# Router logits taken from the unnormalised rows with a mean-centred router weight, and the expert loop unrolled by four

A Trainium2 kernel in raw Bass, reviewed for correctness before it was run.

## The reference

~~~python
import numpy as np
import jax
import jax.numpy as jnp
def _softmax(x, axis=-1):
    return jax.nn.softmax(x, axis=axis)
def _gelu(x):
    return jax.nn.gelu(x, approximate=True)
def _silu(x):
    return jax.nn.silu(x)
def _sigmoid(x):
    return jax.nn.sigmoid(x)
def _layernorm(x, axis=-1, eps=1e-05):
    m = jnp.mean(x, axis=axis, keepdims=True)
    v = jnp.var(x, axis=axis, keepdims=True)
    return (x - m) / jnp.sqrt(v + eps)
def _scatter_add(tgt, idx, src, axis=0):
    return tgt.at[idx].add(src)
def _segment_sum(src, seg, n):
    return jax.ops.segment_sum(src, seg, n)
kernel_name = 'mk_gps_d1_gnn_r32_f3f986'
def setup_inputs(seed: int=0):
    np.random.seed(seed)
    _w = jnp.asarray
    def _rec_inputs():
        import jax
        import jax.numpy as jnp
        _gk = jax.random.key(seed)
        x = -0.0002117 + 1 * jax.random.normal(jax.random.fold_in(_gk, 1), (3125, 256), jnp.float32)
        _s = jax.random.randint(jax.random.fold_in(_gk, 2), (25000,), 0, 3125, jnp.int32)
        _d = jax.random.randint(jax.random.fold_in(_gk, 3), (25000,), 0, 3125, jnp.int32)
        _loop = jnp.arange(3125, dtype=jnp.int32)
        src = jnp.concatenate([_s, _d, _loop])
        dst = jnp.concatenate([_d, _s, _loop])
        _o = jnp.argsort(dst, stable=True)
        src = src[_o]
        dst = dst[_o]
        edge_weight = jax.random.uniform(jax.random.fold_in(_gk, 12), (53125,), jnp.float32, 0.0, 1)
        return (x, src, dst, edge_weight)
    x, src, dst, edge_weight = _rec_inputs()
    def _L0_gnn_setup():
        import jax, jax.numpy as jnp
        import numpy as np
        N_NODES = 3125
        N_EDGES = 100000
        N_IN = 256
        N_OUT = 256
        key = jax.random.key(seed)
        k1, k2, k3, k4, k5 = jax.random.split(key, 5)
        x = jax.random.normal(k1, (N_NODES, N_IN), dtype=jnp.float32)
        W = jax.random.normal(k2, (N_IN, N_OUT), dtype=jnp.float32) * (1.0 / np.sqrt(N_IN))
        edge_row = jax.random.randint(k3, (N_EDGES,), 0, N_NODES, dtype=jnp.int32)
        edge_col = jax.random.randint(k4, (N_EDGES,), 0, N_NODES, dtype=jnp.int32)
        edge_val = jax.random.uniform(k5, (N_EDGES,), dtype=jnp.float32)
        return {'x': x, 'W': W, 'edge_row': edge_row, 'edge_col': edge_col, 'edge_val': edge_val}
    _L0_gnn_all = _L0_gnn_setup()
    _L0_gnn_in = {k: v for k, v in _L0_gnn_all.items() if k in ('W',)}
    del _L0_gnn_all
    def _L0_mix_setup():
        import jax, jax.numpy as jnp
        import numpy as np
        HEADS = 8
        DIM_HEAD = 32
        SCALE = DIM_HEAD ** (-0.5)
        EPS = 1e-05
        def _layernorm_gamma(x, gamma):
            mu = jnp.mean(x, axis=-1, keepdims=True)
            var = jnp.var(x, axis=-1, keepdims=True)
            return (x - mu) * jax.lax.rsqrt(var + EPS) * gamma
        key = jax.random.key(seed)
        k1, k2, k3 = jax.random.split(key, 3)
        B, N, D = (8, 512, 256)
        hidden = HEADS * DIM_HEAD
        x = jax.random.normal(k1, (B, N, D), dtype=jnp.float32)
        Wqkv = jax.random.normal(k2, (D, 3 * hidden), dtype=jnp.float32) * D ** (-0.5)
        Wout = jax.random.normal(k3, (hidden, D), dtype=jnp.float32) * hidden ** (-0.5)
        gamma = jnp.ones((D,), dtype=jnp.float32)
        return {'x': x, 'Wqkv': Wqkv, 'Wout': Wout, 'gamma': gamma}
    _L0_mix_all = _L0_mix_setup()
    _L0_mix_in = {k: v for k, v in _L0_mix_all.items() if k in ('Wqkv', 'Wout', 'gamma')}
    del _L0_mix_all
    def _L0_ffn_setup():
        import jax, jax.numpy as jnp
        import numpy as np
        N_EXPERTS = 8
        TOP_K = 2
        key = jax.random.key(seed)
        ks = jax.random.split(key, 5)
        B, T, C, E, H = (8, 64, 256, 8, 682)
        scale = 1.0 / np.sqrt(C)
        return {'x': jax.random.normal(ks[0], (B, T, C), dtype=jnp.float32), 'router_w': jax.random.normal(ks[1], (E, C), dtype=jnp.float32) * scale, 'w1': jax.random.normal(ks[2], (E, H, C), dtype=jnp.float32) * scale, 'w2': jax.random.normal(ks[3], (E, C, H), dtype=jnp.float32) * (1.0 / np.sqrt(H)), 'w3': jax.random.normal(ks[4], (E, H, C), dtype=jnp.float32) * scale}
    _L0_ffn_all = _L0_ffn_setup()
    _L0_ffn_in = {k: v for k, v in _L0_ffn_all.items() if k in ('router_w', 'w1', 'w2', 'w3')}
    del _L0_ffn_all
    return {'x': x, 'src': src, 'dst': dst, 'edge_weight': edge_weight, 'L0_gnn_W': _L0_gnn_in['W'], 'L0_mix_Wqkv': _L0_mix_in['Wqkv'], 'L0_mix_Wout': _L0_mix_in['Wout'], 'L0_mix_gamma': _L0_mix_in['gamma'], 'L0_ffn_router_w': _L0_ffn_in['router_w'], 'L0_ffn_w1': _L0_ffn_in['w1'], 'L0_ffn_w2': _L0_ffn_in['w2'], 'L0_ffn_w3': _L0_ffn_in['w3']}
def reference(x, src, dst, edge_weight, L0_gnn_W, L0_mix_Wqkv, L0_mix_Wout, L0_mix_gamma, L0_ffn_router_w, L0_ffn_w1, L0_ffn_w2, L0_ffn_w3):
    import jax
    import jax.numpy as jnp
    def _L0_gnn_ref(x, W, edge_row, edge_col, edge_val):
        import jax, jax.numpy as jnp
        import numpy as np
        N_NODES = 3125
        N_EDGES = 100000
        N_IN = 256
        N_OUT = 256
        support = jnp.matmul(x, W)
        msgs = support[edge_col] * edge_val[:, None]
        out = jax.ops.segment_sum(msgs, edge_row, num_segments=N_NODES)
        return out
    def _L0_mix_ref(x, Wqkv, Wout, gamma):
        import jax, jax.numpy as jnp
        import numpy as np
        HEADS = 8
        DIM_HEAD = 32
        SCALE = DIM_HEAD ** (-0.5)
        EPS = 1e-05
        def _layernorm_gamma(x, gamma):
            mu = jnp.mean(x, axis=-1, keepdims=True)
            var = jnp.var(x, axis=-1, keepdims=True)
            return (x - mu) * jax.lax.rsqrt(var + EPS) * gamma
        B, N, D = x.shape
        qkv = x @ Wqkv
        q, k, v = jnp.split(qkv, 3, axis=-1)
        def to_heads(t):
            return t.reshape(B, N, HEADS, DIM_HEAD).transpose(0, 2, 1, 3)
        q, k, v = map(to_heads, (q, k, v))
        q = jax.nn.softmax(q, axis=-1) * SCALE
        k = jax.nn.softmax(k, axis=2)
        context = jnp.einsum('bhnd,bhne->bhde', k, v)
        out = jnp.einsum('bhde,bhnd->bhne', context, q)
        out = out.transpose(0, 2, 1, 3).reshape(B, N, HEADS * DIM_HEAD)
        out = out @ Wout
        return _layernorm_gamma(out, gamma)
    def _L0_ffn_ref(x, router_w, w1, w2, w3):
        import jax, jax.numpy as jnp
        import numpy as np
        N_EXPERTS = 8
        TOP_K = 2
        B, T, C = x.shape
        flat = x.reshape(-1, C)
        logits = flat @ router_w.T
        probs = jax.nn.softmax(logits, axis=-1)
        topk_probs, topk_idx = jax.lax.top_k(probs, TOP_K)
        topk_probs = topk_probs / (jnp.sum(topk_probs, axis=-1, keepdims=True) + 1e-09)
        onehot = jax.nn.one_hot(topk_idx, N_EXPERTS, dtype=flat.dtype)
        gates = jnp.einsum('nk,nke->ne', topk_probs, onehot)
        h1 = jnp.einsum('nc,ehc->neh', flat, w1)
        h3 = jnp.einsum('nc,ehc->neh', flat, w3)
        h = jax.nn.silu(h1) * h3
        y = jnp.einsum('neh,ech->nec', h, w2)
        out = jnp.einsum('ne,nec->nc', gates, y)
        return out.reshape(B, T, C)
    xn = _layernorm(x, axis=-1)
    x = x + _L0_gnn_ref(xn, L0_gnn_W, src, dst, edge_weight) + _L0_mix_ref(xn[None], L0_mix_Wqkv, L0_mix_Wout, L0_mix_gamma)[0]
    x = x + _L0_ffn_ref(_layernorm(x, axis=-1)[None], L0_ffn_router_w, L0_ffn_w1, L0_ffn_w2, L0_ffn_w3)[0]
    return x
_drawn_inputs = setup_inputs
def setup_inputs(seed=0):
    import zlib
    import numpy as np
    out = dict(_drawn_inputs(seed))
    spreads = {'L0_mix_gamma': (1.0, 0.2)}
    factors = {}
    for name, (base, spread) in spreads.items():
        noise = np.random.default_rng([zlib.crc32(name.encode()), seed]).standard_normal(out[name].shape)
        drawn = base * np.exp(spread * noise) if base else spread * noise
        out[name] = jnp.asarray(drawn.astype(out[name].dtype))
    for name, factor in factors.items():
        out[name] = (out[name] * factor).astype(out[name].dtype)
    return out
~~~

## The kernel before

This version passed the check below.

Parts that the change does not touch are left out, as marked.

~~~python
import concourse.bass as bass
from concourse import mybir
from contextlib import ExitStack, contextmanager
def gps_layer_program(nc, x, src, dst, edge_weight, w_gnn, w_qkv, w_out, gamma, w_router, w_up, w_down,
                      x_out, support_table, edge_table, norm_table):
    f32, i32, u8 = mybir.dt.float32, mybir.dt.int32, mybir.dt.uint8
    f32r = mybir.dt.float32r
    f16, bf16 = mybir.dt.float16, mybir.dt.bfloat16
    ALU, ACT, AX = mybir.AluOpType, mybir.ActivationFunctionType, mybir.AxisListType
    L = 128
    N, D = x.shape
    T = 25
    P = N // T
    E = src.shape[0]
    C = E // P
    DC = D // L
    HEADS, DH = 8, 32
    HPC = L // DH
    XP = w_router.shape[1]
    H = w_up.shape[3] // 2
    HB = H // 2
    HC = -(-H // L)
    HL = H - (HC - 1) * L
    EPS = 1e-05
    SCALE = DH ** -0.5
    ROUND = 1.5 * 2.0 ** 23
    GU = 8
    GTURNS = -(-((E + T * (L - 1)) // L) // GU)
    NCH = GTURNS * GU
    NBLK = (2 * N + XP * (L - 1)) // L
    SA, SB_ = 13, 12
    SU = SA + SB_
    HK = 5
    NB = HK
    PEC = T * HK
    STURNS = (C - PEC) // SU
    SFIRST = 4
    LOW = 2048.0
    ROW = 128
    QK = 4
    GB = 5
# ... lines 42 to 44 left out
    with ctx:
        def sb(name, shape, dt=f32):
            return ctx.enter_context(nc.sbuf_tensor(name, shape, dt))
        def sem(name):
            return ctx.enter_context(nc.semaphore(name))
        state_place = -(-nc.sbuf_base // 32) * 32
        state = sb("state", [L, 2 * T * D])
        acc = state[0:P, 0:T * D].rearrange("p (t d) -> p t d", d=D)
        norm_all = state[:, T * D:2 * T * D]
        norm = norm_all[0:P, :].rearrange("p (t d) -> p t d", d=D)
        gbuf = norm_all[:, 0:GU * D].rearrange("p (k n) -> p k n", k=GU)
        onehot = norm_all[:, GU * D:GU * (D + P)].rearrange("p (k n) -> p k n", k=GU)
        accf = state[0:P, 0:T * D]
        normf = norm_all[0:P, :]
        ident = sb("ident", [L, L])
        upper = sb("upper", [P, P])
        ones = sb("ones", [P, L])
        lane_row = sb("lane_row", [L, L])
        lane_no = lane_row[:, 0:P]
        chunk_tile = sb("chunk_tile", [1, NCH], i32)
        block_expert = sb("block_expert", [1, NBLK], i32)
        small = sb("small", [L, 960])
        WUP, WDN = XP * DC * 2 * H, XP * HC * D
        arena_place = -(-nc.sbuf_base // 32) * 32
        arena = sb("arena", [L, WUP + WDN])
        wup = arena[:, 0:WUP]
        wdn = nc.alloc_sbuf_tensor_at("wdn", [L, WDN], f32, offset=arena_place + 4 * WUP)
        wdn_high = nc.alloc_sbuf_tensor_at("wdn_high", [L, WDN], f32r, offset=state_place)
        wdn_low = nc.alloc_sbuf_tensor_at("wdn_low", [L, WDN], f32r, offset=arena_place + 4 * WUP)
        at = [0]
        def carve(cols, rows=L):
            a = at[0]
            at[0] += cols
            assert at[0] <= WUP + WDN
            return arena[0:rows, a:a + cols]
        src_i, dst_i = carve(C, P).bitcast(i32), carve(C, P).bitcast(i32)
# ... lines 81 to 86 left out
        MW = C // 4 + 1
# ... lines 88 to 103 left out
        Q = carve(T * D, P)
        K = carve(T * D, P)
        V = carve(T * DC * (L + 1), P)
# ... lines 107 to 113 left out
        WORK = -(-(DC * L + 2 * H + 2 * D) // 8) * 8 + 2 * HC * L
# ... lines 115 to 119 left out
        edge_target = work[:, NCH * 4:NCH * 5]
        def hot_buffers(place, at, cols, dt):
            return place[0:P, at:at + NB * cols // 2].bitcast(dt).rearrange("p (k q) -> p k q", q=cols)
        assert NB * 5 * L // 2 <= NCH * 5 and NB * (L + NCH) // 2 <= T * MW
# ... lines 124 to 134 left out
        X = [state[:, WDN + k * D:WDN + (k + 1) * D] for k in range(2)]
        assert WDN + 2 * D <= 2 * T * D
        XT = wcarve(DC * L).rearrange("p (c n) -> p c n", c=DC)
        silu = wcarve(H).rearrange("p (a n) -> p a n", a=2)
        G = wcarve(H)
        GT_high, GT_low = (nc.alloc_sbuf_tensor_at(name, [L, HC, L], f32r, offset=work_place + 4 * (WORK - n * HC * L))
                           for name, n in (("GT_high", 2), ("GT_low", 1)))
        Y = [wcarve(D), wcarve(D)]
# ... lines 143 to 153 left out
        tile_no = s_carve(T)
        count = s_carve(T, P)
        first_slot = s_carve(T, P)
        blocks = s_carve(T)
# ... lines 158 to 161 left out
        spread = s_carve(T, P)
        rstd = s_carve(T, P)
        qmax = s_carve(HEADS, P)
        qsum = s_carve(HEADS, P)
        qrec = s_carve(HEADS, P)
        kneg = s_carve(DC)
        krec = s_carve(DC)
        wr_sb = s_carve(DC * XP).rearrange("p (c n) -> p c n", c=DC)
        gate = s_carve(2 * T, P).rearrange("p (k t) -> p k t", k=2)
        node_no = s_carve(T, P)
# ... lines 172 to 176 left out
        block_dest = s_carve(NBLK).bitcast(i32)
        block_gate = s_carve(NBLK)
        block_node = s_carve(NBLK)
        block_empty = s_carve(NBLK)
        TX = T * XP
        rw = work[0:P, 0:7 * TX + 4 * T]
        def r3(n):
            return rw[:, n * TX:(n + 1) * TX].rearrange("p (t e) -> p t e", e=XP)
        PT = 9
        probs, key, first, second, both, cum, place = (r3(n) for n in range(7))
        r1 = [rw[:, 7 * TX + n * T:7 * TX + (n + 1) * T] for n in range(4)]
        keys = [key, both]
        pair_slot = rw[:, 7 * TX:7 * TX + 2 * T].rearrange("p (k t) -> p k t", k=2)
        pair_block = rw[:, 7 * TX + 2 * T:7 * TX + 4 * T].rearrange("p (k t) -> p k t", k=2)
        RP = 2
        rxT = work[:, 7 * TX + 4 * T:7 * TX + 4 * T + 2 * RP * DC * P].rearrange("p (k c n) -> p k c n", k=2, n=P)
        lane_hot = [norm_all[0:P, 0:T * L].rearrange("p (t q) -> p t q", q=L),
                    norm_all[0:P, T * L:2 * T * L].rearrange("p (t q) -> p t q", q=L)]
        block_hot = [accf[:, k * T * 2 * NBLK:(k + 1) * T * 2 * NBLK].rearrange("p (t f j) -> p t f j", f=2, j=NBLK)
                     for k in range(2)]
        pair_tiles = [slice(t0, min(t0 + PT, T)) for t0 in range(0, T, PT)]
        expert_rev = sb("expert_rev", [P, XP])
        ps = ctx.enter_context(nc.psum_tensor("ps", [L, 8, 512], f32))
        s_edges = sem("s_edges")
        s_x = sem("s_x")
# ... lines 202 to 211 left out
        count_ready = sem("count_ready")
        base_ready = sem("base_ready")
        slots_ready = sem("slots_ready")
        rec_weights_ready = sem("rec_weights_ready")
# ... lines 216 to 221 left out
        scattered = [sem("scattered0"), sem("scattered1")]
        var_ready = sem("var_ready")
        std_ready = sem("std_ready")
        xn_ready = sem("xn_ready")
# ... lines 226 to 246 left out
        qT_ready = sem("qT_ready")
        mix_psum = sem("mix_psum")
        mix_copied = sem("mix_copied")
        gidx_ready = sem("gidx_ready")
        gidx_staged = sem("gidx_staged")
        map_ready = sem("map_ready")
        map_step = sem("map_step")
        gathered = [sem(f"gathered{k}") for k in range(GU)]
        onehot_ready = sem("onehot_ready")
        chunk_summed = sem("chunk_summed")
        chunk_added = sem("chunk_added")
        norm_ready = sem("norm_ready")
        rT_psum = sem("rT_psum")
        rT_ready = sem("rT_ready")
        logits_ready = sem("logits_ready")
        pair_count_ready = sem("pair_count_ready")
        pair_base_ready = sem("pair_base_ready")
        expert_map_ready = sem("expert_map_ready")
        x1_ready = sem("x1_ready")
        x1_out = sem("x1_out")
        norm_out = sem("norm_out")
        pair_blocks_hot = sem("pair_blocks_hot")
        pair_lanes_hot = sem("pair_lanes_hot")
        pair_values_hot = sem("pair_values_hot")
        pairs_placed = sem("pairs_placed")
# ... lines 272 to 290 left out
        class Steps:
            def __init__(self, eng, s):
                self.eng, self.s, self.n = eng, s, 0
            def mark(self, ins):
                ins.then_inc(self.s, 1)
                self.n = self.n + 1
                return self.n
            def wait(self, but=0):
                self.eng.wait_ge(self.s, self.n - but)
            def link(self, ins):
                self.mark(ins)
                self.wait()
            def link_apart(self, ins):
                self.link(ins)
# ... lines 305 to 318 left out
        SPLIT = P // 16 * 16
        def split_wdn(eng, experts):
            for e in experts:
                at = slice(e * HC * D, (e + 1) * HC * D)
                eng.wait_ge(wdn_rounded, e + 1)
                eng.tensor_tensor(wdn_low[:, at], wdn[:, at], wdn_high[:, at], ALU.subtract).then_inc(wdn_split, 1)
        @block.sync
        def _(sp):
# ... lines 327 to 335 left out
            sp.dma_start(wout_sb, w_out.rearrange("(c p) n -> p c n", p=L)).then_inc(s_w, 16)
            sp.dma_start(wr_sb, w_router.rearrange("(c p) n -> p c n", p=L)).then_inc(s_w, 16)
            sp.dma_start(gamma_sb, gamma).then_inc(s_w, 16)
            sp.wait_ge(zeros_ready, 1)
# ... lines 340 to 349 left out
            for e in range(XP):
# ... lines 351 to 359 left out
                piece += 1
            sp.wait_ge(x1_ready, 1)
            sp.dma_start(out_rows[0:SPLIT], accf[0:SPLIT]).then_inc(x1_out, 16)
            sp.dma_start(out_rows[SPLIT:P], accf[SPLIT:P]).then_inc(x1_out, 16)
            for g in range(T // GB):
                sp.wait_ge(norm_ready, GB * (g + 1))
                cols = slice(g * GB * D, (g + 1) * GB * D)
                sp.dma_start(norm_rows[0:SPLIT, cols], normf[0:SPLIT, cols]).then_inc(norm_out, 16)
# ... lines 368 to 370 left out
        def _(pool):
# ... lines 372 to 375 left out
            steps.mark(pool.memset(ident[:], 0.0))
            steps.wait()
            pool.affine_select(out=upper[:], in_=upper[:], compare_op=ALU.is_gt, fill=0.0, base=0,
                               pattern=[[1, P]], channel_multiplier=-1).then_inc(s_const, 1)
            pool.affine_select(out=ident[:], in_=ident[:], compare_op=ALU.not_equal, fill=1.0, base=0,
                               pattern=[[-1, L]], channel_multiplier=1).then_inc(s_const, 1)
            pool.memset(ones[:], 1.0).then_inc(s_const, 1)
            pool.iota(chunk_no, [[1, NCH]], base=0, channel_multiplier=0,
                      allow_small_or_imprecise_dtypes=True).then_inc(s_const, 1)
# ... lines 385 to 398 left out
            def scatter_half(i, h, first):
# ... lines 400 to 403 left out
                steps.mark(pool.tensor_copy(stage_rec[h][:], rec[:, bass.ds((i * SU + at0) * 2, n * 2)]))
                steps.wait()
                apart(pool)
                for c in range(n):
# ... lines 408 to 476 left out
        def _(act):
# ... lines 478 to 482 left out
            act.sem_inc(proj_free_act, 2)
            act.wait_ge(var_ready, 1)
            act.activation(rstd, rstd, ACT.Sqrt).then_inc(std_ready, 1)
            def tile_T(bank):
                return ps[:, bank, 0:DC * P].rearrange("p (c n) -> p c n", c=DC)
# ... lines 488 to 504 left out
            copy_T(0, 0)
            with act.Fori(0, T // 2) as i:
                projections(2 * i, 0, True)
                projections(2 * i + 1, 1, True)
            projections(T - 1, 0, False)
            act.wait_ge(kshift_psum, 1)
            copy(kshift, ps[0:P, 1, 0:D]).then_inc(kshift_ready, 1)
            with act.Fori(0, T // GB) as g:
                for r in range(GB):
                    t = g * GB + r
                    act.wait_ge(k_shifted, t + 1)
                    act.activation(K[:, bass.ds(t * D, D)], K[:, bass.ds(t * D, D)], ACT.Exp).then_inc(k_exped, 1)
            def mixed(t, k):
                act.wait_ge(mix_psum, t + 1)
                act.activation(K[:, bass.ds(t * D, D)], ps[0:P, 3 * k + 1, 0:D], ACT.Copy).then_inc(mix_copied, 1)
            with act.Fori(0, T // 2) as i:
                mixed(2 * i, 0)
                mixed(2 * i + 1, 1)
            mixed(T - 1, 0)
            act.wait_ge(var_ready, 2)
            act.activation(rstd, rstd, ACT.Sqrt).then_inc(std_ready, 1)
            act.wait_ge(gidx_ready, 1)
            with act.Fori(0, GTURNS) as i:
                for h in range(2):
                    act.wait_ge(chunk_summed, i * GU + GU // 2 * (h + 1))
                    apart(act)
                    copy(stage_gidx[h][:], gidx[:, bass.ds(i * GU + GU // 2 * h, GU // 2)]).then_inc(gidx_staged, 1)
            act.wait_ge(var_ready, 3)
            act.activation(rstd, rstd, ACT.Sqrt).then_inc(std_ready, 1)
            def router_copy(g, k, tiles):
                act.wait_ge(rT_psum, g + 1)
                n = tiles * DC
                copy(rxT[:, k, 0:n, :], ps[:, 4 + k, 0:n * P].rearrange("p (c n) -> p c n", n=P)).then_inc(rT_ready, 1)
            with act.Fori(0, T // (2 * RP)) as i:
                router_copy(2 * i, 0, RP)
                router_copy(2 * i + 1, 1, RP)
            router_copy(T // RP, 0, T % RP)
            act.wait_ge(var_ready, 4)
            act.activation(probs, probs, ACT.Exp).then_inc(std_ready, 1)
            def xt_copy(j):
                act.wait_ge(xt_psum, j + 1)
                copy(XT, ps[:, 4, 0:DC * L].rearrange("p (c n) -> p c n", c=DC)).then_inc(xt_ready, 1)
            def do_silu(j):
                act.wait_ge(h_ready, j + 1)
                act.activation(silu, ps[:, 0:2, 0:HB], ACT.Silu).then_inc(silu_ready, 1)
            def round_wdn(experts):
                for e in experts:
                    at = slice(e * HC * D, (e + 1) * HC * D)
                    copy(wdn_high[:, at], wdn[:, at]).then_inc(wdn_rounded, 1)
            def gt_copy(j):
                act.wait_ge(gT_psum, j + 1)
# ... lines 556 to 564 left out
            gt_copy(0)
            with act.Fori(1, NBLK - 1) as j:
                do_silu(j)
                xt_copy(j + 1)
# ... lines 569 to 571 left out
        @block.tensor
        def _(pe):
            def bucket_map(turn, nb, blocks_n, reached, b0, b1):
                pe.matmul(ps[0:nb, b0, 0:1], count[:, 0:nb], ones[0:P, 0:1], start=True, stop=True).then_inc(map_step, 1)
                pe.wait_ge(map_ready, 2 * turn + 1)
                pe.matmul(ps[0:nb, b1, 0:1], upper[0:nb, 0:nb], small_map[0:nb, 0:1], start=True, stop=True)\
                  .then_inc(map_step, 1)
                pe.wait_ge(map_ready, 2 * turn + 2)
                pe.matmul(ps[0:1, b0, 0:blocks_n], ones[0:nb, 0:1], reached, start=True, stop=True).then_inc(map_step, 1)
            pe.wait_ge(s_const, 10)
            pe.wait_ge(count_ready, 1)
            pe.matmul(ps[0:P, 3, 0:T], upper[:], count, start=True, stop=True)
            pe.matmul(ps[:, 3, 32:32 + T], ones[:], count, start=True, stop=True).then_inc(base_ready, 1)
            def transpose_rows(bank, rows):
                for c in range(DC):
                    mm = pe.transpose(ps[:, bank, c * P:(c + 1) * P], rows[:, c * L:(c + 1) * L], ident[0:P, 0:P])
                return mm
            pe.sem_inc(xnT_psum, 2)
            pe.wait_ge(s_w, 16 * 6)
            def transpose_x(t, k):
                pe.wait_ge(xn_ready, t + 1)
                transpose_rows(3 * k, row_in[k]).then_inc(xnT_psum, 1)
            def project(t, k, more):
                if more:
                    transpose_x(t + 1, 1 - k)
# ... lines 597 to 644 left out
            for c in range(DC):
                mm = pe.transpose(ps[:, 0, c * L:(c + 1) * L], context_sb[:, c, :], ident[:])
            mm.then_inc(ctx_ready, 1)
            pe.wait_ge(ctxT_ready, 1)
# ... lines 649 to 656 left out
                    transpose_q(t + 1, 1 - k)
                pe.wait_ge(qT_ready, t + 1)
                for c in range(DC):
                    mm = pe.matmul(ps[0:P, 3 * k + 1, 0:D], row_T[k][:, c, :], mix_w[:, c, :],
                                   start=(c == 0), stop=(c == DC - 1))
                mm.then_inc(mix_psum, 1)
            pe.wait_ge(q_ready, T)
            transpose_q(0, 0)
            for t in range(T):
                if t >= 2:
                    pe.wait_ge(mix_copied, t - 1)
                mix(t, t % 2, t + 1 < T)
            bucket_map(0, T, NCH, chunk_reached, 2, 5)
            pe.sem_inc(chunk_summed, GU)
            with pe.Fori(0, GTURNS) as i:
                for k in range(GU):
                    pe.wait_ge(onehot_ready, i * GU + k + 1)
                    pe.wait_ge(gathered[k], 16 * (i + 1))
                    pe.wait_ge(chunk_added, i * GU + k + 1)
                    pe.matmul(ps[0:P, k % QK, 0:D], onehot[:, k, :], gbuf[:, k, :], start=True, stop=True)\
                        .then_inc(chunk_summed, 1)
            def tiles_of(g):
                return range(g * RP, min((g + 1) * RP, T))
            def transpose_x1(g):
                for t in tiles_of(g):
                    pe.wait_ge(norm_ready, t + 1)
                    for c in range(DC):
                        at = ((t % RP) * DC + c) * P
                        mm = pe.transpose(ps[:, 4 + g % 2, at:at + P], norm[:, t, c * L:(c + 1) * L], ident[0:P, 0:P])
                mm.then_inc(rT_psum, 1)
            transpose_x1(0)
            for g in range(-(-T // RP)):
                if (g + 1) * RP < T:
                    transpose_x1(g + 1)
                pe.wait_ge(rT_ready, g + 1)
                for t in tiles_of(g):
                    for c in range(DC):
                        mm = pe.matmul(ps[0:P, 6, t * XP:(t + 1) * XP], rxT[:, g % 2, (t % RP) * DC + c, :],
                                       wr_sb[:, c, :], start=(c == 0), stop=(c == DC - 1))
                    mm.then_inc(logits_ready, 1)
            pe.wait_ge(pair_count_ready, 1)
            pe.matmul(ps[0:P, 7, 0:XP], upper[:], count[:, 0:XP], start=True, stop=True)
            pe.matmul(ps[:, 7, 32:32 + XP], ones[:], count[:, 0:XP], start=True, stop=True).then_inc(pair_base_ready, 1)
            for k in range(2):
                for t in range(T):
                    if t % PT == 0:
                        pe.wait_ge(pair_lanes_hot, k * len(pair_tiles) + t // PT + 1)
                        pe.wait_ge(pair_values_hot, k * len(pair_tiles) + t // PT + 1)
                    mm = pe.matmul(ps[:, 3, 0:2 * NBLK], lane_hot[k][:, t, :],
                                   block_hot[k][:, t, :, :].rearrange("p f j -> p (f j)"),
                                   start=(k == 0 and t == 0), stop=(k == 1 and t == T - 1))
            mm.then_inc(pairs_placed, 1)
            bucket_map(1, XP, NBLK, block_reached, 6, 7)
            pe.wait_ge(expert_map_ready, 1)
            pe.wait_ge(s_wup, 16 * 3 * XP)
            def experts(j, n):
                return nc.values_load_multi_w_load_instructions(
                    block_expert[0:1, bass.ds(j, n)], engines=(mybir.EngineType.PE,), min_val=0, max_val=XP - 1)[1]
            def x_transpose(j, k, turn):
                pe.wait_ge(x_loaded[k], 16 * turn)
                for c in range(DC):
                    mm = pe.transpose(ps[:, 4, c * L:(c + 1) * L], X[k][:, c * L:(c + 1) * L], ident[:])
                mm.then_inc(xt_psum, 1)
            def up(j, e):
# ... lines 721 to 727 left out
            def g_transpose(j):
                pe.wait_ge(g_ready, j + 1)
                for c in range(HC):
                    w = L if c < HC - 1 else HL
                    mm = pe.transpose(ps[0:w, 5 + c // 4, (c % 4) * L:(c % 4 + 1) * L], G[:, c * L:c * L + w], ident[:])
                mm.then_inc(gT_psum, 1)
            def down(j, e):
# ... lines 735 to 748 left out
                    pe.wait_ge(y_ready, j - 1)
                if not split:
                    pe.wait_ge(wdn_split, XP)
                down(j - 1, before)
                g_transpose(j)
            x_transpose(0, 0, 1)
            e = experts(0, 3)
            up(0, e[0])
            x_transpose(1, 1, 1)
            g_transpose(0)
            turn(1, 1, 2, True, e[0], e[1], split=False)
            turn(2, 0, 2, True, e[1], e[2])
            with pe.Fori(1, NBLK // 2 - 1) as i:
                e = experts(2 * i, 3)
                turn(2 * i + 1, 1, i + 2, True, e[0], e[1])
                turn(2 * i + 2, 0, i + 2, True, e[1], e[2])
            e = experts(NBLK - 2, 2)
            turn(NBLK - 1, 1, 0, False, e[0], e[1])
            pe.wait_ge(y_ready, NBLK - 1)
            down(NBLK - 1, e[1])
        @block.vector
        def _(dve):
            v = nc.vector
            steps = Steps(dve, s_dve)
            v.memset(rank, 0.0).then_inc(s_dve, 1)
            v.memset(kmax, -3.0e38).then_inc(s_dve, 1)
            v.memset(context_sb, 0.0).then_inc(s_dve, 1)
            v.memset(V4[:, :, :, L], 1.0).then_inc(s_dve, 1)
# ... lines 777 to 784 left out
            steps.mark(v.scalar_tensor_tensor(rec.rearrange("p (c r) -> p c r", r=2)[:, :, 0], dst_i, float(ROW),
                                              row_of, ALU.mult, ALU.add))
            with steps.loop(0, T // GB, GB) as g:
                for k in range(GB):
                    b = g * GB + k
                    steps.mark(v.tensor_scalar(masks[:, bass.ds(b * 4 * MW, C)], tile_of, tile_no[0:P, bass.ds(b, 1)], 0.0, ALU.is_equal,
                                               ALU.add, accum_out=count[:, bass.ds(b, 1)]))
                steps.wait()
            dve.sem_inc(count_ready, 1)
            def bucket_map(turn, nb, blocks_n, number, reached, out_i, b0, b1):
# ... lines 795 to 804 left out
            def block_counts(nb, bank):
# ... lines 806 to 811 left out
                steps.link(v.scalar_tensor_tensor(first_slot[:, 0:nb], first_slot[:, 0:nb], float(L),
                                                  ps[0:P, bank, 0:nb], ALU.mult, ALU.add))
            dve.wait_ge(base_ready, 1)
            block_counts(T, 3)
            def slots(c0, c1):
                cols = slice(c0, c1)
                for b in range(T + 1):
# ... lines 819 to 821 left out
                    if b > 0:
                        steps.wait(but=1 if b < T else 0)
                        counted = ps[0:P, 3 + (b - 1) % GB, :]
                        steps.mark(v.copy_predicated(rank[:, cols], mask[b - 1][:, cols], counted[:, cols]))
                        if c1 < C:
                            steps.mark(v.tensor_copy(first_slot[:, b - 1:b], counted[:, c1 - 1:c1]))
                steps.wait()
                steps.link(v.tensor_scalar(rank[:, cols], rank[:, cols], -1.0, None, ALU.add))
                steps.link(v.tensor_scalar(tmp[:, cols], rank[:, cols], 1.0 / L, -0.5 + 0.5 / L, ALU.mult, ALU.add))
# ... lines 831 to 858 left out
            def deviation(turn):
# ... lines 860 to 864 left out
                steps.link(v.tensor_scalar(rstd, rstd, 1.0 / D, EPS, ALU.mult, ALU.add))
                v.scalar_tensor_tensor(rstd, spread, 0.25, rstd, ALU.mult, ALU.add).then_inc(var_ready, 1)
                dve.wait_ge(std_ready, turn)
                steps.link(v.reciprocal(rstd, rstd))
            def acc_tile(t):
                return accf[:, bass.ds(t * D, D)]
            with steps.loop(0, T // GB, GB) as g:
                for r in range(GB):
                    steps.mark(v.bn_stats(tile_stats(g * GB + r), acc_tile(g * GB + r)))
            steps.wait()
            deviation(1)
            def by_head(a):
                return a.rearrange("p (h d) -> p h d", h=HEADS)
            def normalise(t, k):
                dve.wait_ge(xnT_psum, t + 1)
                v.tensor_scalar(row_in[k], acc_tile(t), mean[:, bass.ds(t, 1)], rstd[:, bass.ds(t, 1)],
                                ALU.subtract, ALU.mult).then_inc(xn_ready, 1)
            def q_divide(t):
                dve.wait_ge(q_exped, t + 1)
# ... lines 884 to 898 left out
            def use_projections(t, k, before, more):
# ... lines 900 to 906 left out
                v.tensor_tensor(by_head(Q[:, bass.ds(t * D, D)]), by_head(q),
                                qmax.unsqueeze(2).broadcast_to([P, HEADS, DH]), ALU.subtract).then_inc(q_shifted, 1)
                steps.link(v.tensor_tensor(kmax, kk, kmax, ALU.max))
                dve.sem_inc(proj_free_dve, 1)
# ... lines 911 to 925 left out
            with dve.Fori(0, T // GB) as g:
                for r in range(GB):
                    kt = K[:, bass.ds((g * GB + r) * D, D)]
                    v.tensor_tensor(kt, kt, kshift, ALU.subtract).then_inc(k_shifted, 1)
            dve.wait_ge(ctx_ready, 1)
            for c in range(DC):
                for h in range(HPC):
                    r = slice(h * DH, (h + 1) * DH)
                    steps.mark(v.tensor_copy(context_sb[r, c, r], ps[r, 4 + c, r]))
            steps.wait()
            dve.sem_inc(ctx_masked, 1)
            for c in range(DC):
# ... lines 938 to 942 left out
            for c in range(DC):
                steps.mark(v.tensor_scalar(mix_w[:, c, :], ps[:, 1, c * D:(c + 1) * D], krec[:, c:c + 1], None, ALU.mult))
            steps.wait()
            steps.link(v.tensor_reduce(kneg, mix_w, AX.X, ALU.add))
            steps.link(v.tensor_scalar(kneg, kneg, 1.0 / D, None, ALU.mult))
            for c in range(DC):
                steps.mark(v.tensor_scalar(mix_w[:, c, :], mix_w[:, c, :], kneg[:, c:c + 1], None, ALU.subtract))
            steps.wait()
            dve.sem_inc(mixw_ready, 1)
            def attended(t, k, stats):
# ... lines 953 to 962 left out
            attended(1, 1, False)
            with steps.loop(1, T // 2, 4) as i:
                attended(2 * i, 0, True)
                attended(2 * i + 1, 1, True)
            attended(T - 1, 0, True)
            output_stats(T - 2)
            output_stats(T - 1)
            steps.wait()
            deviation(2)
            with steps.loop(0, T // GB, GB) as g:
                for r in range(GB):
                    t = g * GB + r
                    steps.mark(v.scalar_tensor_tensor(acc_tile(t), K[:, bass.ds(t * D, D)], rstd[:, bass.ds(t, 1)],
                                                      acc_tile(t), ALU.mult, ALU.add))
            steps.wait()
            bucket_map(0, T, NCH, chunk_no[0:T], chunk_reached, chunk_tile[:], 2, 5)
            dve.wait_ge(s_recs, 16)
            dve.wait_ge(s_support_out, 32)
            dve.wait_ge(edge_psum_ready, 1)
            both_numbers = rec_in.rearrange("p (c r) -> p c r", r=2)
            first_number = both_numbers[:, :, 0]
            steps.mark(v.tensor_tensor(both_numbers[:, :, 1], both_numbers[:, :, 1], ps[:, 6, 0:NCH], ALU.add))
            steps.link(v.tensor_tensor(first_number, first_number, ps[:, 7, 0:NCH], ALU.add))
            steps.link(v.tensor_scalar(edge_target, first_number, 1.0 / ROW, -0.5 + 0.5 / ROW, ALU.mult, ALU.add))
            steps.link(v.tensor_scalar(edge_target, edge_target, ROUND, -ROUND, ALU.add, ALU.add))
            v.tensor_copy(gidx, edge_target).then_inc(gidx_ready, 1)
            steps.link(v.scalar_tensor_tensor(edge_row, edge_target, -float(ROW), first_number, ALU.mult, ALU.add))
            def edge_rows_of(c, k):
                v.tensor_scalar(onehot[:, k, :], lane_no, edge_row[:, bass.ds(c, 1)],
# ... lines 992 to 1002 left out
            for k in range(GU):
                edge_rows_of(k, k)
            with dve.Fori(0, GTURNS - 1) as i:
                add_blocks(i, True)
            add_blocks(GTURNS - 1, False)
            dve.sem_inc(x1_ready, 1)
            with steps.loop(0, T // GB, GB) as g:
                for r in range(GB):
                    steps.mark(v.bn_stats(tile_stats(g * GB + r), acc_tile(g * GB + r)))
            steps.wait()
            deviation(3)
            with dve.Fori(0, T // GB) as g:
                for r in range(GB):
                    t = g * GB + r
                    v.tensor_scalar(normf[:, bass.ds(t * D, D)], acc_tile(t), mean[:, bass.ds(t, 1)],
                                    rstd[:, bass.ds(t, 1)], ALU.subtract, ALU.mult).then_inc(norm_ready, 1)
            dve.wait_ge(logits_ready, T)
            lg = ps[0:P, 6, 0:TX].rearrange("p (t e) -> p t e", e=XP)
            def over_experts(a):
                return a.unsqueeze(2).broadcast_to([P, T, XP])
            def over_tiles(a):
                return a.unsqueeze(1).broadcast_to([P, T, XP])
            steps.link(v.tensor_reduce(r1[0], lg, AX.X, ALU.max))
            v.tensor_tensor(probs, lg, over_experts(r1[0]), ALU.subtract).then_inc(var_ready, 1)
            dve.wait_ge(std_ready, 4)
            steps.link(v.tensor_reduce(r1[0], probs, AX.X, ALU.add))
            steps.link(v.reciprocal(r1[1], r1[0]))
            steps.link(v.tensor_tensor(probs, probs, over_experts(r1[1]), ALU.mult))
            def pick(mine, top):
                steps.link(v.tensor_reduce(top, probs, AX.X, ALU.max))
                steps.link(v.tensor_tensor(key, probs, over_experts(top), ALU.is_equal))
                steps.link(v.tensor_tensor(key, key, over_tiles(expert_rev[:]), ALU.mult))
                steps.link(v.tensor_reduce(r1[0], key, AX.X, ALU.max))
                steps.link(v.tensor_tensor(mine, key, over_experts(r1[0]), ALU.is_equal))
            pick(first, r1[1])
            steps.link(v.scalar_tensor_tensor(probs, first, -2.0, probs, ALU.mult, ALU.add))
            pick(second, r1[2])
            steps.link(v.tensor_tensor(r1[0], r1[1], r1[2], ALU.add))
            steps.link(v.tensor_scalar(r1[0], r1[0], 1e-9, None, ALU.add))
            steps.link(v.reciprocal(r1[3], r1[0]))
            steps.mark(v.tensor_tensor(gate[:, 0, :], r1[1], r1[3], ALU.mult))
            steps.mark(v.tensor_tensor(gate[:, 1, :], r1[2], r1[3], ALU.mult))
            steps.wait()
            steps.link(v.tensor_tensor(both, first, second, ALU.add))
            for e in range(XP):
                steps.mark(v.tensor_tensor_scan(cum[:, :, e], both[:, :, e], both[:, :, e], 0.0, ALU.add, ALU.max))
            steps.wait()
            v.tensor_copy(count[:, 0:XP], cum[:, T - 1, :]).then_inc(pair_count_ready, 1)
            dve.wait_ge(pair_base_ready, 1)
            block_counts(XP, 7)
            steps.link(v.tensor_scalar(first_slot[:, 0:XP], first_slot[:, 0:XP], -1.0, None, ALU.add))
            steps.link(v.tensor_tensor(place, cum, over_tiles(first_slot[:, 0:XP]), ALU.add))
            dve.wait_ge(norm_out, 16 * 2 * (T // GB))
            dve.wait_ge(x1_out, 32)
            for k, mine in enumerate((first, second)):
                steps.mark(v.tensor_tensor(keys[k], mine, place, ALU.mult))
            steps.wait()
            for k in range(2):
                steps.mark(v.tensor_reduce(pair_slot[:, k, :], keys[k], AX.X, ALU.add))
            steps.wait()
            steps.link(v.tensor_scalar(pair_block, pair_slot, 1.0 / L, -0.5 + 0.5 / L, ALU.mult, ALU.add))
            steps.link(v.tensor_scalar(pair_block, pair_block, ROUND, -ROUND, ALU.add, ALU.add))
# ... lines 1065 to 1088 left out
            def gt_copy(j):
# ... lines 1090 to 1094 left out
                v.tensor_tensor(GT_low[:, 0:4, :], ps[:, 5, :].rearrange("p (c n) -> p c n", n=L), GT_high[:, 0:4, :],
                                ALU.subtract).then_inc(gT_dve, 1)
                steps.wait()
                v.tensor_tensor(GT_low[:, 4, :], last, GT_high[:, 4, :], ALU.subtract).then_inc(gT_dve, 1)
                v.tensor_tensor(GT_low[0:HL, 5, :], left, GT_high[0:HL, 5, :], ALU.subtract).then_inc(gT_dve, 1)
            def y_copy(j, k, first):
                dve.wait_ge(y_psum, j + 1)
# ... lines 1102 to 1120 left out
def kernel(x, src, dst, edge_weight, L0_gnn_W, L0_mix_Wqkv, L0_mix_Wout, L0_mix_gamma,
# ... lines 1122 to 1126 left out
    L = 128
    N, D = x.shape
    E = src.shape[0]
    XP, H, _ = L0_ffn_w1.shape
    HC = -(-H // L)
    T = 25
# ... lines 1133 to 1146 left out
    for name, a in ins.items():
        a = np.ascontiguousarray(a)
        arrays[f"in_{name}"] = a
        args.append(nc.dram_tensor(f"in_{name}", a.shape, _mybir.dt.from_np(a.dtype), kind="ExternalInput").ap())
    args.append(nc.dram_tensor("x_out", (N + L, D), f32, kind="ExternalOutput").ap())
    chunks = -(-((E + T * (L - 1)) // L) // 8) * 8
    args.append(nc.dram_tensor("support_table", (N, D), f32, kind="Internal").ap())
    args.append(nc.dram_tensor("edge_table", (L * chunks, 2), f32, kind="Internal").ap())
    args.append(nc.dram_tensor("norm_table", (N, D), f32, kind="Internal").ap())
# ... lines 1156 to 1159 left out
~~~

## The change

The change lets the router start as soon as the node rows are summed, instead of waiting for the second layer norm. The router weight has its column mean removed once: a matmul with ones sums the weight, and VectorE subtracts the scaled sum. The raw rows are then transposed and multiplied, and the row's `rstd` scales the logits afterwards. The expert loop on TensorE is also unrolled to four turns a trip, so each block's expert number is loaded once within a trip.

~~~diff
--- before.py
+++ after.py
@@ -57,9 +57,9 @@
         accf = state[0:P, 0:T * D]
         normf = norm_all[0:P, :]
         ident = sb("ident", [L, L])
         upper = sb("upper", [P, P])
-        ones = sb("ones", [P, L])
+        ones = sb("ones", [L, L])
         lane_row = sb("lane_row", [L, L])
         lane_no = lane_row[:, 0:P]
         chunk_tile = sb("chunk_tile", [1, NCH], i32)
         block_expert = sb("block_expert", [1, NBLK], i32)
@@ -185,8 +185,9 @@
         PT = 9
         probs, key, first, second, both, cum, place = (r3(n) for n in range(7))
         r1 = [rw[:, 7 * TX + n * T:7 * TX + (n + 1) * T] for n in range(4)]
         keys = [key, both]
+        logits = place
         pair_slot = rw[:, 7 * TX:7 * TX + 2 * T].rearrange("p (k t) -> p k t", k=2)
         pair_block = rw[:, 7 * TX + 2 * T:7 * TX + 4 * T].rearrange("p (k t) -> p k t", k=2)
         RP = 2
         rxT = work[:, 7 * TX + 4 * T:7 * TX + 4 * T + 2 * RP * DC * P].rearrange("p (k c n) -> p k c n", k=2, n=P)
@@ -255,8 +256,9 @@
         onehot_ready = sem("onehot_ready")
         chunk_summed = sem("chunk_summed")
         chunk_added = sem("chunk_added")
         norm_ready = sem("norm_ready")
+        router_sum_ready = sem("router_sum_ready")
         rT_psum = sem("rT_psum")
         rT_ready = sem("rT_ready")
         logits_ready = sem("logits_ready")
         pair_count_ready = sem("pair_count_ready")
@@ -528,15 +530,18 @@
                 for h in range(2):
                     act.wait_ge(chunk_summed, i * GU + GU // 2 * (h + 1))
                     apart(act)
                     copy(stage_gidx[h][:], gidx[:, bass.ds(i * GU + GU // 2 * h, GU // 2)]).then_inc(gidx_staged, 1)
-            act.wait_ge(var_ready, 3)
-            act.activation(rstd, rstd, ACT.Sqrt).then_inc(std_ready, 1)
             def router_copy(g, k, tiles):
                 act.wait_ge(rT_psum, g + 1)
                 n = tiles * DC
                 copy(rxT[:, k, 0:n, :], ps[:, 4 + k, 0:n * P].rearrange("p (c n) -> p c n", n=P)).then_inc(rT_ready, 1)
-            with act.Fori(0, T // (2 * RP)) as i:
+            BEFORE = 2
+            for g in range(2 * BEFORE):
+                router_copy(g, g % 2, RP)
+            act.wait_ge(var_ready, 3)
+            act.activation(rstd, rstd, ACT.Sqrt).then_inc(std_ready, 1)
+            with act.Fori(BEFORE, T // (2 * RP)) as i:
                 router_copy(2 * i, 0, RP)
                 router_copy(2 * i + 1, 1, RP)
             router_copy(T // RP, 0, T % RP)
             act.wait_ge(var_ready, 4)
@@ -580,9 +585,9 @@
                 pe.matmul(ps[0:1, b0, 0:blocks_n], ones[0:nb, 0:1], reached, start=True, stop=True).then_inc(map_step, 1)
             pe.wait_ge(s_const, 10)
             pe.wait_ge(count_ready, 1)
             pe.matmul(ps[0:P, 3, 0:T], upper[:], count, start=True, stop=True)
-            pe.matmul(ps[:, 3, 32:32 + T], ones[:], count, start=True, stop=True).then_inc(base_ready, 1)
+            pe.matmul(ps[:, 3, 32:32 + T], ones[0:P], count, start=True, stop=True).then_inc(base_ready, 1)
             def transpose_rows(bank, rows):
                 for c in range(DC):
                     mm = pe.transpose(ps[:, bank, c * P:(c + 1) * P], rows[:, c * L:(c + 1) * L], ident[0:P, 0:P])
                 return mm
@@ -665,8 +670,11 @@
             for t in range(T):
                 if t >= 2:
                     pe.wait_ge(mix_copied, t - 1)
                 mix(t, t % 2, t + 1 < T)
+            for c in range(DC):
+                mm = pe.matmul(ps[:, 1, 0:XP], ones[:], wr_sb[:, c, :], start=(c == 0), stop=(c == DC - 1))
+            mm.then_inc(router_sum_ready, 1)
             bucket_map(0, T, NCH, chunk_reached, 2, 5)
             pe.sem_inc(chunk_summed, GU)
             with pe.Fori(0, GTURNS) as i:
                 for k in range(GU):
@@ -678,13 +686,13 @@
             def tiles_of(g):
                 return range(g * RP, min((g + 1) * RP, T))
             def transpose_x1(g):
                 for t in tiles_of(g):
-                    pe.wait_ge(norm_ready, t + 1)
                     for c in range(DC):
                         at = ((t % RP) * DC + c) * P
-                        mm = pe.transpose(ps[:, 4 + g % 2, at:at + P], norm[:, t, c * L:(c + 1) * L], ident[0:P, 0:P])
+                        mm = pe.transpose(ps[:, 4 + g % 2, at:at + P], acc[:, t, c * L:(c + 1) * L], ident[0:P, 0:P])
                 mm.then_inc(rT_psum, 1)
+            pe.wait_ge(x1_ready, 1)
             transpose_x1(0)
             for g in range(-(-T // RP)):
                 if (g + 1) * RP < T:
                     transpose_x1(g + 1)
@@ -695,9 +703,9 @@
                                        wr_sb[:, c, :], start=(c == 0), stop=(c == DC - 1))
                     mm.then_inc(logits_ready, 1)
             pe.wait_ge(pair_count_ready, 1)
             pe.matmul(ps[0:P, 7, 0:XP], upper[:], count[:, 0:XP], start=True, stop=True)
-            pe.matmul(ps[:, 7, 32:32 + XP], ones[:], count[:, 0:XP], start=True, stop=True).then_inc(pair_base_ready, 1)
+            pe.matmul(ps[:, 7, 32:32 + XP], ones[0:P], count[:, 0:XP], start=True, stop=True).then_inc(pair_base_ready, 1)
             for k in range(2):
                 for t in range(T):
                     if t % PT == 0:
                         pe.wait_ge(pair_lanes_hot, k * len(pair_tiles) + t // PT + 1)
@@ -757,12 +765,14 @@
             x_transpose(1, 1, 1)
             g_transpose(0)
             turn(1, 1, 2, True, e[0], e[1], split=False)
             turn(2, 0, 2, True, e[1], e[2])
-            with pe.Fori(1, NBLK // 2 - 1) as i:
-                e = experts(2 * i, 3)
-                turn(2 * i + 1, 1, i + 2, True, e[0], e[1])
-                turn(2 * i + 2, 0, i + 2, True, e[1], e[2])
+            with pe.Fori(0, (NBLK - 4) // 4) as i:
+                e = list(experts(4 * i + 2, 2))
+                for u in range(4):
+                    turn(4 * i + 3 + u, (3 + u) % 2, 2 * i + 3 + u // 2, True, e[u], e[u + 1])
+                    if u < 3:
+                        e.append(experts(4 * i + 4 + u, 1)[0])
             e = experts(NBLK - 2, 2)
             turn(NBLK - 1, 1, 0, False, e[0], e[1])
             pe.wait_ge(y_ready, NBLK - 1)
             down(NBLK - 1, e[1])
@@ -975,8 +985,13 @@
                     steps.mark(v.scalar_tensor_tensor(acc_tile(t), K[:, bass.ds(t * D, D)], rstd[:, bass.ds(t, 1)],
                                                       acc_tile(t), ALU.mult, ALU.add))
             steps.wait()
             bucket_map(0, T, NCH, chunk_no[0:T], chunk_reached, chunk_tile[:], 2, 5)
+            dve.wait_ge(router_sum_ready, 1)
+            for c in range(DC):
+                steps.mark(v.scalar_tensor_tensor(wr_sb[:, c, :], ps[:, 1, 0:XP], -1.0 / D, wr_sb[:, c, :],
+                                                  ALU.mult, ALU.add))
+            steps.wait()
             dve.wait_ge(s_recs, 16)
             dve.wait_ge(s_support_out, 32)
             dve.wait_ge(edge_psum_ready, 1)
             both_numbers = rec_in.rearrange("p (c r) -> p c r", r=2)
@@ -1021,10 +1036,11 @@
             def over_experts(a):
                 return a.unsqueeze(2).broadcast_to([P, T, XP])
             def over_tiles(a):
                 return a.unsqueeze(1).broadcast_to([P, T, XP])
-            steps.link(v.tensor_reduce(r1[0], lg, AX.X, ALU.max))
-            v.tensor_tensor(probs, lg, over_experts(r1[0]), ALU.subtract).then_inc(var_ready, 1)
+            steps.link(v.tensor_tensor(logits, lg, over_experts(rstd), ALU.mult))
+            steps.link(v.tensor_reduce(r1[0], logits, AX.X, ALU.max))
+            v.tensor_tensor(probs, logits, over_experts(r1[0]), ALU.subtract).then_inc(var_ready, 1)
             dve.wait_ge(std_ready, 4)
             steps.link(v.tensor_reduce(r1[0], probs, AX.X, ALU.add))
             steps.link(v.reciprocal(r1[1], r1[0]))
             steps.link(v.tensor_tensor(probs, probs, over_experts(r1[1]), ALU.mult))
~~~

## The check

The check is the build for the chip, then a run in the instruction-level simulator with its race detector on. The run must end, and the outputs must be finite and agree with the reference within bounds. The ways it can end:

A. it passes
B. a data race: two accesses to the same memory (SBUF, PSUM or DRAM) that nothing orders, a PSUM bank conflict among them
C. a semaphore race: a wait that different increments can meet, or an increment or clear that is not ordered with a wait and can change what the wait sees
D. deadlock or hang: instructions wait on each other for ever, whether the build finds the cycle, the simulator stops, or the run times out
E. NaN or inf turns up in an output or on the way
F. wrong values: finite, but they differ from the reference by more than the check allows
G. a read of memory that was never written or still holds another tile's data, or an access out of bounds
H. the build refuses the kernel: no space, an operand or instruction that the hardware rules do not allow, or a check of the builder such as low-precision accumulation
I. the chip stops the program with an error

## The review, before the run

**New PSUM write to bank 1 (least trust).** After the mix loop, TensorE now runs `pe.matmul(ps[:, 1, 0:XP], ones[:], wr_sb[:, c, :], ...)` with no wait in front of it.

Mix tile `t` lands in `ps[0:P, 3 * k + 1, 0:D]` with `k = t % 2`. Tile 24 has `k = 0`, so its result is in bank 1, columns 0 to 255. ScalarE evacuates it in `mixed(T - 1, 0)`, which waits for `mix_psum >= 25`, reads `ps[0:P, 1, 0:D]` and increments `mix_copied`.

The last wait on that semaphore in the loop is `pe.wait_ge(mix_copied, t - 1)` at `t = 24`. It asks for 23, which covers tiles 0 to 22. The wait on `qT_ready` comes before tile 24's own matmul and cannot order a later copy. Nothing after `mix(24, 0, False)` waits for 25.

So the ScalarE read of `[0:125, bank 1, 0:256]` and the TensorE write of `[0:128, bank 1, 0:8]` are unordered. The increment that releases ScalarE also marks the point where TensorE goes straight on to the router sum. The old code went to `bucket_map(0, T, NCH, chunk_reached, 2, 5)`, which uses banks 2 and 5 only. Bank 1 was next written in the gather loop, behind `onehot_ready`, long after the copy.

The Trainium skill's page on PSUM says that two engines on one bank and quadrant must be kept apart by a semaphore. If the write landed first, eight columns of tile 24's attention output would hold weight sums.

**Other uses of the router sum.** VectorE reads bank 1 after `dve.wait_ge(router_sum_ready, 1)` and closes with `steps.wait()`. The gather's bank 1 write follows a later `onehot_ready`. Safe.

**`wr_sb`.** It is loaded under `s_w`, and TensorE has waited for `16 * 6`. VectorE rewrites it after the sum matmuls complete. TensorE reads it again only after `x1_ready`, which VectorE raises later. Safe.

**`rxT` written earlier.** It occupies `work` columns 1500 to 2500 and overlaps edge buffers that end at 2200. ScalarE writes it after `rT_psum`, which follows `x1_ready` and all `onehot_ready` waits, so the edge reads are finished. The buffer behind `tile_stats` is not shown and is now live at the same time. It probably sits in `small`, which has room for its 150 columns.

**`acc` read by TensorE.** SP already read it after `x1_ready`. VectorE reuses it as `block_hot` only after `logits_ready`. Safe.

**`logits = place`.** It uses columns 1200 to 1400 of `rw`, clear of `rxT`, and `place` is written only after the logits are consumed. Safe.

**Router counts.** ScalarE copies groups 0 to 3, then `Fori(2, 6)` covers 4 to 11, then group 12. That makes 13 groups, matching TensorE. TensorE no longer waits for `norm_ready`, so putting `Sqrt` after four copies makes no cycle.

**Expert loop.** `NBLK = 56`, so there are 13 trips of four turns, covering 3 to 54. The turn argument `2i + 3 + u // 2` equals the old `i + 2` for each block. `e[u]` and `e[u + 1]` are blocks `4i + 2 + u` and `4i + 3 + u`. Correct.

**`ones` at 128 rows.** Both visible matmuls against `count` use `ones[0:P]`, and the memset covers the whole tensor. An elided `ones[:]` is a small risk.

**Numerics.** `rstd * (x @ (W - colmean W))` equals the router applied to the normalised row. In fp32, with entries of a few units, top-two flips are very unlikely.

Chances: A 3%, B 90%, C 1%, D 1%, E 0.5%, F 2.5%, G 0.5%, H 1%, I 0.5%.

Forecast: B

## The result

The version failed with a data race.

~~~text
PsumBankConflict: PSUM bank conflict (core 0): Activation READ(ps) and the earlier PE WRITE(ps) both use PSUM bank 1, partitions 0-31, and nothing orders them: the earlier instruction is PE instruction #941 and engine Activation is only synchronized with PE instructions through #939. Two engines may not access one 2048-byte PSUM bank within the same 32-partition quadrant at the same time, reads included and whether or not their bytes overlap (here partitions 0-127 on PE and 0-124 on Activation): the bank is one single-ported RAM per partition and the hardware does not arbitrate. On trn2 the NEFF runs to completion and NRT reports TRAINIUM_NC_ERROR_TYPE_PSUM_COLLISION (NRT_EXEC_COMPLETED_WITH_ERR, code 1004), a colliding read can return corrupted data and a colliding Activation or DVE write is mostly dropped; measured for every pairing of a PE write, an Activation read or write and a DVE read or write in one block, clean across quadrants and across banks. Order the two with a semaphore wait, or put them on different banks. (neuron-cc's scheduler fences such pairs, in a pass concourse does not run; Tile serializes the accesses to each PSUM bank.)
Prior Instruction I-1816 :  PE Matmult out=[dt.float32@ps_set+512:[[4096, 128], [1, 8]]] in=[dt.float32@small_set+386:[[960, 128], [1, 8]], dt.float32@ones_set:[[128, 128], [1, 128]]] start_tensor_calc=False stop_tensor_calc=True tile_size=(128, 128) tile_position=(0, 0)  update:S[router_sum_ready]++1
Current Instruction I-1245 : ACT Activation wait:S[mix_psum]>=25 out=[dt.float32@arena_set+25243:[[34112, 125], [1, 256]]] in=[dt.float32@ps_set+512:[[4096, 125], [1, 256]], 0, 1, 0] func=ActivationFunctionType.Copy  update:S[mix_copied]++1
~~~

## The repair

A later version passed the same check. Against the failing version:

~~~diff
--- before.py
+++ after.py
@@ -666,19 +666,19 @@
                                    start=(c == 0), stop=(c == DC - 1))
                 mm.then_inc(mix_psum, 1)
             pe.wait_ge(q_ready, T)
             transpose_q(0, 0)
             for t in range(T):
                 if t >= 2:
                     pe.wait_ge(mix_copied, t - 1)
                 mix(t, t % 2, t + 1 < T)
             for c in range(DC):
-                mm = pe.matmul(ps[:, 1, 0:XP], ones[:], wr_sb[:, c, :], start=(c == 0), stop=(c == DC - 1))
+                mm = pe.matmul(ps[:, 5, 256:256 + XP], ones[:], wr_sb[:, c, :], start=(c == 0), stop=(c == DC - 1))
             mm.then_inc(router_sum_ready, 1)
             bucket_map(0, T, NCH, chunk_reached, 2, 5)
             pe.sem_inc(chunk_summed, GU)
             with pe.Fori(0, GTURNS) as i:
                 for k in range(GU):
                     pe.wait_ge(onehot_ready, i * GU + k + 1)
                     pe.wait_ge(gathered[k], 16 * (i + 1))
                     pe.wait_ge(chunk_added, i * GU + k + 1)
                     pe.matmul(ps[0:P, k % QK, 0:D], onehot[:, k, :], gbuf[:, k, :], start=True, stop=True)\
@@ -982,19 +982,19 @@
             with steps.loop(0, T // GB, GB) as g:
                 for r in range(GB):
                     t = g * GB + r
                     steps.mark(v.scalar_tensor_tensor(acc_tile(t), K[:, bass.ds(t * D, D)], rstd[:, bass.ds(t, 1)],
                                                       acc_tile(t), ALU.mult, ALU.add))
             steps.wait()
             bucket_map(0, T, NCH, chunk_no[0:T], chunk_reached, chunk_tile[:], 2, 5)
             dve.wait_ge(router_sum_ready, 1)
             for c in range(DC):
-                steps.mark(v.scalar_tensor_tensor(wr_sb[:, c, :], ps[:, 1, 0:XP], -1.0 / D, wr_sb[:, c, :],
+                steps.mark(v.scalar_tensor_tensor(wr_sb[:, c, :], ps[:, 5, 256:256 + XP], -1.0 / D, wr_sb[:, c, :],
                                                   ALU.mult, ALU.add))
             steps.wait()
             dve.wait_ge(s_recs, 16)
             dve.wait_ge(s_support_out, 32)
             dve.wait_ge(edge_psum_ready, 1)
             both_numbers = rec_in.rearrange("p (c r) -> p c r", r=2)
             first_number = both_numbers[:, :, 0]
             steps.mark(v.tensor_tensor(both_numbers[:, :, 1], both_numbers[:, :, 1], ps[:, 6, 0:NCH], ALU.add))
             steps.link(v.tensor_tensor(first_number, first_number, ps[:, 7, 0:NCH], ALU.add))
~~~

## Which parts matter

Each of these was run through the same check:

- only the part of the repair at lines 675 to 675 (from `mm = pe.matmul(ps[:, 1, 0:XP], ones[:], wr_sb[:, c, :], start=(c == 0)`) of the failing version: gave wrong values ("output 0 (3125, 256): relative error 2.630e-02 (under 2e-2 is asked for); farthest at (1623, 209): 4.890302658081055 for 3.3905367851257324")
- only the part of the repair at lines 991 to 991 (from `steps.mark(v.scalar_tensor_tensor(wr_sb[:, c, :], ps[:, 1, 0:XP], -1.0`) of the failing version: failed with a data race, as before

## Why

**The fault.** The added router sum, `pe.matmul(ps[:, 1, 0:XP], ones[:], wr_sb[:, c, :], start=(c == 0), stop=(c == DC - 1))`, writes PSUM bank 1 straight after the mix loop, with no wait in front of it. Bank 1 may still hold the last attention tile, which ScalarE has not yet copied out.

**Which tile is in the bank.** The mix loop calls `mix(t, t % 2, t + 1 < T)` and writes `ps[0:P, 3 * k + 1, 0:D]`. With `T = 25`, the last tile is 24 with `k = 0`, so it lands in bank 1, columns 0 to 255. ScalarE evacuates it in `mixed(T - 1, 0)`, which waits for `mix_psum` to reach 25 and then increments `mix_copied`.

**What TensorE has waited for.** The loop's guard is `pe.wait_ge(mix_copied, t - 1)`. At `t = 24` it asks for 23, which covers tiles 0 to 22. Tile 22 is the previous user of bank 1, so the guard is enough for `mix(24, ...)` itself. No wait for 25 stands between that call and the router sum.

**The order of events.** The last mix matmul raises `mix_psum` to 25. That one increment releases ScalarE to read bank 1, and TensorE goes on to the two sum matmuls in the same bank. The message names the second of them: `start_tensor_calc=False stop_tensor_calc=True`, with an update of `router_sum_ready`, so it is `c = 1`. ScalarE is ordered only through PE #939. The numbers fit #939 as the last mix matmul and #940 as the `c = 0` sum, but the listing does not print those two.

The earlier version did not meet this. After the loop it went to `bucket_map(0, T, NCH, chunk_reached, 2, 5)`, on banks 2 and 5. Its next bank 1 write was in the gather loop, behind `onehot_ready`, which VectorE raises after `deviation(2)`. That call waits for the ScalarE `Sqrt`, which follows the tile 24 copy in ScalarE's program.

**The repair.** It has two lines. The sum is written to `ps[:, 5, 256:256 + XP]`, and VectorE reads it from there.

- Moving only the write removes the race, but VectorE then reads bank 1, where the sum no longer is. The visible code leaves tile 24's attention output in columns 0 to 7. The run gave wrong values, relative error 2.630e-02.
- Moving only the read leaves the race as before.

The moved matmul therefore removes the race, and the moved read keeps the arithmetic right. This is a cure, because the sum and tile 24 no longer share a bank. It does not silence the checker.

`bucket_map` later uses bank 5 too, at `ps[0:nb, b1, 0:1]` with `start=True`. The sum is complete by then. The Trainium skill's PSUM page says that such a start clears written-bits over the bank and not data, so columns 256 to 263 survive until VectorE reads them. The full repair passed with this arrangement.

Waiting for `mix_copied` to reach `T` before the sum, with bank 1 kept, would also order the two. That is not run.

**Not involved.** The repair leaves the 128-row `ones`, `logits = place`, the reordered `router_copy` calls, the transposes of `acc` and the unrolled expert loop untouched, and the repaired version passes with all of them.

**Not settled.** No run shows whether the racing version's values would have been wrong if the conflict had been let through.

## On a chip

It could do harm on a chip: the Trainium skill's PSUM page reports that a TensorE write meeting a ScalarE read in one bank and quadrant raises the collision error (status 1004), and that the read mostly returns wrong data. By the code, a sum that lands before the copy would also replace columns 0 to 7 of tile 24 with weight sums. Whether the two overlap in time on a chip was not run.

## The review in hindsight

The review named the fault and the right letter. The deciding step was to carry the ping-pong to its last trip: "Tile 24 has `k = 0`, so its result is in bank 1", set beside "It asks for 23, which covers tiles 0 to 22." It then compared the banks that followed the loop before and after the change, which explains why the old code was safe without a final wait.

One point was left unsaid. The harm it spelt out, eight overwritten columns of tile 24's attention output, is right for the case it names, in which the write lands first. The PSUM page it cites says that colliding reads can be corrupted across the reader's own stream even at disjoint columns, so if the two overlap in time the exposure is not limited to those eight columns of the 256-column copy. This did not affect the forecast.

## What to carry to other kernels

A double-buffered loop that waits for a copy count of `t - 1`, which covers tiles up to `t - 2`, before it writes tile `t` does not by that wait order its last two copies with what the writer does after the loop. When code is added directly after such a loop, list the banks those last tiles occupy, and either choose another bank, after checking that bank's own readers and writers, or wait for the full copy count. When a scratch result moves to another bank, move its reader too, and check that any later start flag in that bank comes after the accumulation is complete.
